# A change to a kernel

A Trainium2 kernel in raw Bass. Each change is traced through the code before it is run; then its result is given, and at the end why.

## The inputs

From the reference program:

~~~python
kernel_name = 'mk_flamingo_gated_d1_seqx_r8_686d32'
~~~

The reference program's inputs, by name, type and shape:

~~~text
x: float32 [16, 56, 256]
ctx_2048: float32 [16, 1500, 256]
mask_BxS2_ik0: int32 [16, 1500]
g_xattn: float32 [1]
g_ffn: float32 [1]
L0_xattn_Wq: float32 [256, 256]
L0_xattn_bq: float32 [256]
L0_xattn_Wk: float32 [256, 256]
L0_xattn_bk: float32 [256]
L0_xattn_Wv: float32 [256, 256]
L0_xattn_bv: float32 [256]
L0_xattn_Wo: float32 [256, 256]
L0_xattn_bo: float32 [256]
L0_xattn_ln_gamma: float32 [256]
L0_xattn_ln_beta: float32 [256]
L0_xattn_residual_scale: float32 []
L0_ffn_router_gate: float32 [8, 256]
L0_ffn_expert_gate_up: float32 [8, 256, 256]
L0_ffn_expert_down: float32 [8, 128, 256]
~~~

## The kernel

This version passes the check below. Lines that stand in the diff are not repeated here, as marked.

~~~python
from contextlib import ExitStack
import numpy as np
# ... lines 3 to 8 stand in the diff
AX_X = mybir.AxisListType.X
P = 128
B, S, H = 16, 56, 256
T = 1500
NH, HD = 16, 16
HALVES = H // P
CHUNKS = 3
CT = T // CHUNKS
TT = 125
TPC = CT // TT
# ... lines 19 to 24 stand in the diff
GROUPS = 4
SLOTS = NH // GROUPS
ACC = SLOTS * S
NE, FF = 8, 128
EPS_LN = 1e-5
CLIP = 50.0
E_HI, E_LO = float(np.exp(50.0)), float(np.exp(-50.0))
FMAX = float(np.finfo(np.float32).max)
LIM = 10000.0
def flamingo(nc, x_d, ctx_d, mask_d, gx_d, gf_d, wq_d, bq_d, wk_d, bk_d, wv_d, bv_d, wo_d, bo_d,
             gamma_d, beta_d, rs_d, router_d, gate_up_d, down_d, out_d):
    with ExitStack() as ctx:
        def sb(name, shape, dt=F32):
            return ctx.enter_context(nc.sbuf_tensor(name, shape, dt))
        def sem(name):
            return ctx.enter_context(nc.semaphore(name))
        def after(engine, semaphore, count):
            if isinstance(count, int) and count <= 0:
# ... lines 43 to 58 stand in the diff
        mask_i = sb("mask_i", [P, B * NT], I32)
        attend = sb("attend", [P, B * NT])
        mask_scale = sb("mask_scale", [P, NT])
        mask_bias = sb("mask_bias", [P, NT])
        x_sb = sb("x_sb", [P, RT, H])
# ... lines 64 to 90 stand in the diff
        V_BANK = 6
# ... lines 92 to 100 stand in the diff
        rows_ready = sem("rows_ready")
        t_mm, t_out = sem("t_mm"), sem("t_out")
# ... lines 103 to 109 stand in the diff
        epi = sem("epi")
        o_mm, o_out = sem("o_mm"), sem("o_out")
        r_mm, r_out, e_out = sem("r_mm"), sem("r_out"), sem("e_out")
        shifted = sem("shifted")
        gu_mm, silu_out, act_out = sem("gu_mm"), sem("silu_out"), sem("act_out")
        d_mm, d_out = sem("d_mm"), sem("d_out")
        y_done, stored = sem("y_done"), sem("stored")
        block = ctx.enter_context(nc.Block())
# ... lines 118 to 141 stand in the diff
        LATE = 16 * (GROUPS + 6)
        @block.gpsimd
        def _(pool):
            for tile, source in ((bq, bq_d), (bk, bk_d)):
                pool.dma_start(tile[:], source).then_inc(small_in, 16)
            pool.dma_start(mask_i[0:TT], mask_d).then_inc(small_in, 16)
# ... lines 148 to 171 stand in the diff
            def transposes(first):
                for r in range(RT):
                    pe.wait_ge(rows_ready, first + r + 1)
                    if first + r >= 2:
                        pe.wait_ge(t_out, first + r - 1)
                    for k in range(HALVES):
                        mm = nc.tensor.transpose(bank[:, (first + r) % 2, P * k:P * (k + 1)],
                                                 normed[:, r, P * k:P * (k + 1)], ident[:])
# ... lines 180 to 208 stand in the diff
                    after(pe, den_out, b)
# ... lines 210 to 219 stand in the diff
            def denominators(b):
                pe.wait_ge(acc_out, b + 1)
                nc.tensor.matmul(den, den_select[:], acc_sb[:], start=True, stop=True,
                                 skip_group_check=True).then_inc(den_mm, 1)
            def batch(b, first, last):
                for i in range(NT):
                    scores(b, i)
# ... lines 227 to 246 stand in the diff
                    if n:
                        pe.wait_ge(q_out, m + 1)
                    for k in range(HALVES):
                        mm = nc.tensor.matmul(bank[:, 2 + m, 0:HALF], wq[:, k, P * m:P * (m + 1)],
                                              rowsT[:, k, HALF * n:HALF * (n + 1)],
# ... lines 252 to 259 stand in the diff
            batch(B - 1, False, True)
            denominators(B - 1)
            pe.wait_ge(late_in, LATE)
            pe.wait_ge(epi, 3 * B)
            for r in range(RT):
                if r >= 2:
                    pe.wait_ge(o_out, r - 1)
                for slot in range(SLOTS):
                    mm = nc.tensor.matmul(bank[:, r % 2, 0:H], ctxn[:, slot, P * r:P * (r + 1)], wo[:, slot, :],
                                          start=(slot == 0), stop=(slot == SLOTS - 1))
                mm.then_inc(o_mm, 1)
            transposes(RT)
            pe.wait_ge(t_out, 2 * RT)
            for r in range(RT):
                for k in range(HALVES):
                    mm = nc.tensor.matmul(bank[:, 2, NE * r:NE * (r + 1)], rowsT[:, k, P * r:P * (r + 1)],
                                          router[:, k, :], start=(k == 0), stop=(k == HALVES - 1))
            mm.then_inc(r_mm, 1)
            def expert_in(e):
                for n in range(2):
                    step = 2 * e + n
                    if step >= 2:
                        pe.wait_ge(act_out, step - 1)
                    for g in range(2):
                        for k in range(HALVES):
                            mm = nc.tensor.matmul(bank[:, 4 + 2 * n + g, 0:HALF], gate_up[:, e, k, g, :],
                                                  rowsT[:, k, HALF * n:HALF * (n + 1)],
                                                  start=(k == 0), stop=(k == HALVES - 1))
                    mm.then_inc(gu_mm, 1)
            def expert_out(e):
                for r in range(RT):
                    step = RT * e + r
                    if r == 0:
                        pe.wait_ge(act_out, 2 * e + 1)
                    if r == RT // 2:
                        pe.wait_ge(act_out, 2 * e + 2)
                    if step >= 2:
                        pe.wait_ge(d_out, step - 1)
                    nc.tensor.matmul(bank[:, step % 2, 0:H], act[:, e % 2, P * r:P * (r + 1)], down[:, e, :],
                                     start=True, stop=True).then_inc(d_mm, 1)
            expert_in(0)
            for e in range(NE):
                if e + 1 < NE:
                    expert_in(e + 1)
                expert_out(e)
        @block.scalar
        def _(act_e):
# ... lines 307 to 340 stand in the diff
                    act_e.wait_ge(q_mm, 2 * n + m + 1)
                    nc.scalar.activation(qT[:, m, HALF * n:HALF * (n + 1)], bank[:, 2 + m, 0:HALF], ACT.Identity,
                                         bias=bq[:, m:m + 1]).then_inc(q_out, 1)
            batch(0, False)
            with act_e.Fori(1, B - 1) as b:
                batch(b, False)
            batch(B - 1, True)
            sqrt_var(1)
            sqrt_var(2)
            act_e.wait_ge(shifted, 1)
            nc.scalar.activation(probs[:], logits[:], ACT.Exp).then_inc(e_out, 1)
            for step in range(2 * NE):
                act_e.wait_ge(gu_mm, step + 1)
                if step >= 2:
                    act_e.wait_ge(act_out, step - 1)
                nc.scalar.activation(silu[:, step % 2, :], bank[:, 4 + 2 * (step % 2), 0:HALF],
                                     ACT.Silu).then_inc(silu_out, 1)
        @block.vector
        def _(dve):
            count = [0]
            def step(ins):
                count[0] += 1
                ins.then_inc(chain, 1)
                dve.wait_ge(chain, count[0])
            def clean(t, n):
                f, g, m = fix[:, 0:n], fix_neg[:, 0:n], finite[:, 0:n]
                step(nc.vector.tensor_scalar(f, t, 0.0, LIM, ALU.max, ALU.min))
                step(nc.vector.tensor_scalar(g, t, 0.0, -LIM, ALU.min, ALU.max))
                step(nc.vector.tensor_scalar(m, t, 0.0, 0.0, ALU.mult, ALU.is_equal))
                step(nc.vector.tensor_tensor(f, f, g, ALU.add))
                step(nc.vector.copy_predicated(f, m, t))
            def layernorm(src, dst, n):
                for r in range(RT):
                    step(nc.vector.bn_stats(stats[:, r, :], src[:, r, :]))
                for r in range(RT):
                    step(nc.vector.bn_aggr(moments[:, r, :], stats[:, r, :]))
                step(nc.vector.tensor_scalar(var_eps[:], moments[:, :, 1], EPS_LN, None, ALU.add))
                nc.vector.tensor_copy(newton[:], var_eps[:]).then_inc(var_ready, 1)
                dve.wait_ge(std_ready, n + 1)
                step(nc.vector.reciprocal(rstd[:], rstd[:]))
                step(nc.vector.tensor_tensor(newton[:], rstd[:], rstd[:], ALU.mult))
                step(nc.vector.tensor_tensor(newton[:], newton[:], var_eps[:], ALU.mult))
                step(nc.vector.tensor_scalar(newton[:], newton[:], -0.5, 1.5, ALU.mult, ALU.add))
                step(nc.vector.tensor_tensor(rstd[:], rstd[:], newton[:], ALU.mult))
# ... lines 385 to 399 stand in the diff
            nc.vector.tensor_copy(flat, fix[:]).then_inc(rows_ready, RT)
            copy_transposes(0)
            dve.wait_ge(small_in, SMALL)
# ... lines 403 to 425 stand in the diff
                after(dve, pv_mm, NT * b + i - NV + 1)
                nc.vector.tensor_tensor(v[i % NV][:, :, 0:HD],
# ... lines 428 to 437 stand in the diff
                nc.vector.tensor_copy(acc_sb[:], acc).then_inc(acc_out, 1)
            def den_copy(b):
                dve.wait_ge(den_mm, b + 1)
                nc.vector.tensor_copy(den_sb[:], den).then_inc(den_out, 1)
            def normalise(b):
                dve.wait_ge(den_out, b + 1)
                nc.vector.scalar_tensor_tensor(inv_den[:], den_sb[:], 1e-8, den_sb[:], ALU.mult,
                                               ALU.add).then_inc(epi, 1)
                dve.wait_ge(epi, 3 * b + 1)
                nc.vector.reciprocal(inv_den[:], inv_den[:]).then_inc(epi, 1)
                dve.wait_ge(epi, 3 * b + 2)
                nc.vector.tensor_tensor(ctxn[:, :, bass.ds(b * S, S)],
                                        acc_sb[:].rearrange("p (r s) -> p r s", r=SLOTS),
                                        inv_den[:].rearrange("p (r s) -> p r s", r=SLOTS),
                                        ALU.mult).then_inc(epi, 1)
            def batch(b, first, last):
                if not first:
                    acc_copy(b - 1)
                for i in range(NT):
# ... lines 457 to 471 stand in the diff
            batch(B - 1, False, True)
            acc_copy(B - 1)
            den_copy(B - 1)
            normalise(B - 1)
            dve.wait_ge(late_in, LATE)
            for r in range(RT):
                dve.wait_ge(o_mm, r + 1)
                nc.vector.tensor_tensor(normed[:, r, :], bank[:, r % 2, 0:H], bo[:], ALU.add).then_inc(o_out, 1)
            dve.wait_ge(o_out, RT)
            clean(flat, RT * H)
            step(nc.vector.tensor_scalar(flat, fix[:], rscale[:], None, ALU.mult))
            layernorm(normed, normed, 1)
            over_rows = [P, RT, H]
            step(nc.vector.tensor_tensor(normed[:], normed[:], gamma[:].unsqueeze(1).broadcast_to(over_rows), ALU.mult))
            step(nc.vector.tensor_tensor(normed[:], normed[:], beta[:].unsqueeze(1).broadcast_to(over_rows), ALU.add))
            dve.wait_ge(tanh_ready, 1)
            x_flat = x_sb[:].rearrange("p r h -> p (r h)")
            step(nc.vector.scalar_tensor_tensor(x_flat, flat, tanhs[:, 0:1], x_flat, ALU.mult, ALU.add))
            layernorm(x_sb, normed, 2)
            nc.vector.memset(y[:], 0.0).then_inc(rows_ready, RT)
            copy_transposes(RT)
            dve.wait_ge(r_mm, 1)
            by_row = [P, RT, NE]
            step(nc.vector.tensor_copy(logits[:], bank[:, 2, 0:RT * NE].rearrange("p (r e) -> p r e", r=RT)))
            step(nc.vector.tensor_reduce(row_max[:], logits[:], AX_X, ALU.max))
            nc.vector.tensor_tensor(logits[:], logits[:], row_max[:].unsqueeze(2).broadcast_to(by_row),
                                    ALU.subtract).then_inc(shifted, 1)
            dve.wait_ge(e_out, 1)
            step(nc.vector.tensor_reduce(row_sum[:], probs[:], AX_X, ALU.add))
            step(nc.vector.reciprocal(row_inv[:], row_sum[:]))
            step(nc.vector.tensor_tensor(probs[:], probs[:], row_inv[:].unsqueeze(2).broadcast_to(by_row), ALU.mult))
            pairs = [P, NE, NE]
            for r in range(RT):
                mine = probs[:, r, :].unsqueeze(2).broadcast_to(pairs)
                other = probs[:, r, :].unsqueeze(1).broadcast_to(pairs)
                step(nc.vector.tensor_tensor(above[:, r], other, mine, ALU.is_gt))
                step(nc.vector.tensor_tensor(ties[:, r], other, mine, ALU.is_equal))
                step(nc.vector.tensor_tensor(ties[:, r], ties[:, r], later_expert[:], ALU.mult))
            step(nc.vector.tensor_tensor(above[:], above[:], ties[:], ALU.add))
            step(nc.vector.tensor_reduce(weight[:], above[:], AX_X, ALU.add))
            step(nc.vector.tensor_scalar(weight[:], weight[:], 1.5, None, ALU.is_lt))
            step(nc.vector.tensor_tensor(weight[:], weight[:], probs[:], ALU.mult))
            step(nc.vector.tensor_reduce(row_sum[:], weight[:], AX_X, ALU.add))
            step(nc.vector.reciprocal(row_inv[:], row_sum[:]))
            step(nc.vector.tensor_tensor(weight[:], weight[:], row_inv[:].unsqueeze(2).broadcast_to(by_row), ALU.mult))
            def gate(e):
                for n in range(2):
                    s = 2 * e + n
                    dve.wait_ge(silu_out, s + 1)
                    if e >= 2:
                        dve.wait_ge(d_mm, RT * (e - 1))
                    nc.vector.tensor_tensor(act[:, e % 2, HALF * n:HALF * (n + 1)], silu[:, n, :],
                                            bank[:, 5 + 2 * n, 0:HALF], ALU.mult).then_inc(act_out, 1)
            gate(0)
            for e in range(NE):
                if e + 1 < NE:
                    gate(e + 1)
                for r in range(RT):
                    s = RT * e + r
                    dve.wait_ge(d_mm, s + 1)
                    after(dve, d_out, s - RT + 1)
                    nc.vector.scalar_tensor_tensor(y[:, r, :], bank[:, s % 2, 0:H], weight[:, r, e:e + 1], y[:, r, :],
                                                   ALU.mult, ALU.add).then_inc(d_out, 1)
            dve.wait_ge(d_out, NE * RT)
            nc.vector.scalar_tensor_tensor(flat, y[:].rearrange("p r h -> p (r h)"), tanhs[:, 1:2], x_flat,
                                           ALU.mult, ALU.add).then_inc(y_done, 1)
def kernel(x, ctx_2048, mask_BxS2_ik0, g_xattn, g_ffn, L0_xattn_Wq, L0_xattn_bq, L0_xattn_Wk, L0_xattn_bk,
           L0_xattn_Wv, L0_xattn_bv, L0_xattn_Wo, L0_xattn_bo, L0_xattn_ln_gamma, L0_xattn_ln_beta,
           L0_xattn_residual_scale, L0_ffn_router_gate, L0_ffn_expert_gate_up, L0_ffn_expert_down):
    import concourse.bacc as bacc
    from concourse.bass_utils import run_bass_kernel_spmd
    def rows_by_block(w):
        return np.asarray(w).T.reshape(HALVES, P, -1).transpose(1, 0, 2)
    ctx_l = np.asarray(ctx_2048).reshape(B, CHUNKS, CT, HALVES, P).transpose(0, 1, 4, 3, 2)
    mask_l = np.asarray(mask_BxS2_ik0).reshape(B * NT, TT).T
    wo_l = np.asarray(L0_xattn_Wo).T.reshape(SLOTS, GROUPS, HD, H).transpose(1, 2, 0, 3)
    gu_l = np.asarray(L0_ffn_expert_gate_up).reshape(NE, HALVES, P, FF, 2).transpose(2, 0, 1, 4, 3)
    arrays = {
# ... lines 550 to 556 stand in the diff
        "rs": np.asarray(L0_xattn_residual_scale).reshape(1),
        "router": rows_by_block(L0_ffn_router_gate), "gate_up": gu_l,
        "down": np.asarray(L0_ffn_expert_down).transpose(1, 0, 2),
    }
    arrays = {f"{k}_dram": np.ascontiguousarray(a) for k, a in arrays.items()}
    nc = bacc.Bacc("TRN2", target_bir_lowering=False, num_devices=1)
    args = [nc.dram_tensor(k, a.shape, mybir.dt.from_np(a.dtype), kind="ExternalInput").ap() for k, a in arrays.items()]
    args.append(nc.dram_tensor("out_dram", (ROWS, H), F32, kind="ExternalOutput").ap())
    flamingo(nc, *args)
    result = run_bass_kernel_spmd(nc, [arrays], core_ids=[0])
    return result.results[0]["out_dram"].reshape(B, S, H)
~~~

## The check

Each version is built for the chip and then run in the instruction-level simulator with its race detector on. The run must end, and the outputs must be finite and agree with the reference within bounds. A version can fail by a data race, a semaphore race, a deadlock, NaN or inf, wrong values, a read of memory that it has not written, or a refusal by the build. The simulator fills memory that was never written with NaN and refuses most reads of bytes that still belong to an earlier tile. The race detector takes semaphore waits and drains, with what follows from them, as order. Queue order serves between TensorE's matmuls and transposes, except in the row-tile case below; on another engine it does not order a compute instruction's write after an earlier compute instruction's read, whatever the distance. It also counts as data races, when nothing orders them, two engines on one PSUM bank and 32-partition quadrant, reads included; two matmuls from different row tiles of one tiling mode into one bank and quadrant; and two Pool instructions in which different Q7 cores both read or both write the same 16 partitions, the cores being counted from each operand's start partition. A wait on an engine's compute instruction covers its earlier compute instructions. Most reads of SBUF or PSUM bytes last written under another tensor's name are refused, padding included.

## Change 1, to the kernel above

~~~diff
--- before.py
+++ after.py
@@ -3,6 +3,8 @@
 import concourse.bass as bass
 from concourse import mybir
 F32 = mybir.dt.float32
+F32R = mybir.dt.float32r
+U8 = mybir.dt.uint8
 I32 = mybir.dt.int32
 ALU = mybir.AluOpType
 ACT = mybir.ActivationFunctionType
@@ -19,6 +21,9 @@
 NT = T // TT
 HH = NH // HALVES
 HALF = HH * S
+QG = 4
+QH = NH // QG
+QW = QH * S
 ROWS = B * S
 RT = ROWS // P
 NV, NP_ = 4, 3
@@ -43,16 +48,19 @@
                 return
             engine.wait_ge(semaphore, count)
         ident = sb("ident", [P, P])
-        head_mask = sb("head_mask", [P, HH])
+        head_of, head_mask = sb("head_of", [P, HH]), sb("head_mask", [P, QH])
         den_select = sb("den_select", [P, P])
         later_expert = sb("later_expert", [P, NE, NE])
         wq, wk, wv = (sb(n, [P, HALVES, H]) for n in ("wq", "wk", "wv"))
+        wk_hi, wk_lo, wv_hi, wv_lo = (sb(n, [P, HALVES, H], F32R) for n in ("wk_hi", "wk_lo", "wv_hi", "wv_lo"))
         wo = sb("wo", [P, SLOTS, H])
-        bq, bk = sb("bq", [P, HALVES]), sb("bk", [P, HALVES])
+        bq, bk = sb("bq", [P, HALVES]), sb("bk", [P // 2, QG])
         bv, bo, gamma, beta = (sb(n, [P, H]) for n in ("bv", "bo", "gamma", "beta"))
         router = sb("router", [P, HALVES, NE])
-        gate_up = sb("gate_up", [P, NE, HALVES, 2, FF])
-        down = sb("down", [P, NE, H])
+        q_or_ffn = sb("q_or_ffn", [P, 2 * QG * ROWS])
+        q_rep = [q_or_ffn[:, QG * ROWS * n:QG * ROWS * (n + 1)].rearrange("p (g r) -> p g r", g=QG) for n in range(2)]
+        gate_up = q_or_ffn[:, 0:NE * HALVES * 2 * FF].rearrange("p (e k g f) -> p e k g f", e=NE, k=HALVES, g=2)
+        down = q_or_ffn[:, NE * HALVES * 2 * FF:NE * (HALVES * 2 * FF + H)].rearrange("p (e h) -> p e h", e=NE)
         gates = sb("gates", [P, 3])
         tanhs = sb("tanhs", [P, 2])
         rscale = sb("rscale", [P, 1])
@@ -64,27 +72,28 @@
         normed = sb("normed", [P, RT, H])
         fix = sb("fix", [P, RT * H])
         fix_neg = sb("fix_neg", [P, RT * H])
-        finite = sb("finite", [P, RT * H], I32)
+        finite = sb("finite", [P, RT * H], U8)
         stats = sb("stats", [P, RT, 6])
         moments = sb("moments", [P, RT, 2])
         var_eps, rstd, newton = sb("var_eps", [P, RT]), sb("rstd", [P, RT]), sb("newton", [P, RT])
-        rowsT = sb("rowsT", [P, HALVES, ROWS])
-        qT = sb("qT", [P, HALVES, ROWS])
+        ctxn = sb("ctxn", [P, SLOTS, ROWS])
+        rowsT, qT = ctxn[:, 0:HALVES, :], ctxn[:, HALVES:2 * HALVES, :]
         ctxT = [sb(f"ctxT{c}", [P, HALVES, CT]) for c in range(CHUNKS)]
-        kT = [sb(f"kT{c}", [P, HALVES, CT]) for c in range(CHUNKS)]
-        qbd = sb("qbd", [P, HALVES, HH, S])
-        v = [sb(f"v{n}", [TT, NH, 2 * HD]) for n in range(NV)]
+        ctx_hi = [sb(f"ctx_hi{c}", [P, HALVES, CT], F32R) for c in range(CHUNKS)]
+        ctx_lo = [sb(f"ctx_lo{c}", [P, HALVES, CT], F32R) for c in range(CHUNKS)]
+        k_split = [sb(f"k_split{c}", [P, QG, CT], F32R) for c in range(CHUNKS)]
+        qbd = [sb(f"qbd_{n}", [P, QG, QH, S], F32R) for n in ("hi", "lo")]
+        v = [sb(f"v{n}", [TT, NH, HD + 1]) for n in range(NV)]
         p = [sb(f"p{n}", [TT, NH * S]) for n in range(NP_)]
         acc_sb, den_sb, inv_den = (sb(n, [P, ACC]) for n in ("acc_sb", "den_sb", "inv_den"))
-        ctxn = sb("ctxn", [P, SLOTS, ROWS])
         logits = sb("logits", [P, RT, NE])
         probs = sb("probs", [P, RT, NE])
         weight = sb("weight", [P, RT, NE])
         above, ties = sb("above", [P, RT, NE, NE]), sb("ties", [P, RT, NE, NE])
         row_max, row_sum, row_inv = sb("row_max", [P, RT]), sb("row_sum", [P, RT]), sb("row_inv", [P, RT])
         silu = sb("silu", [P, 2, HALF])
-        act = sb("act", [P, 2, ROWS])
-        y = sb("y", [P, RT, H])
+        act = fix_neg[:].rearrange("p (n r) -> p n r", n=2)
+        y = fix[:].rearrange("p (r h) -> p r h", r=RT)
         bank = ctx.enter_context(nc.psum_tensor("bank", [P, 8, 512], F32))
         S_BANK = [0, 2]
         K_BANK = 4
@@ -92,9 +101,14 @@
         ACC_BANK = 7
         acc = bank[:, ACC_BANK, 0:ACC]
         den = bank[:, ACC_BANK, 256:256 + ACC]
-        x_in, small_in, qk_in, v_in, late_in = (sem(n) for n in ("x_in", "small_in", "qk_in", "v_in", "late_in"))
+        x_in, small_in, late_in = (sem(n) for n in ("x_in", "small_in", "late_in"))
+        wq_in, wk_in, wv_in, bv_in = (sem(n) for n in ("wq_in", "wk_in", "wv_in", "bv_in"))
         ctx_in = [sem(f"ctx_in{c}") for c in range(CHUNKS)]
         consts = sem("consts")
+        w_hi, w_lo = sem("w_hi"), sem("w_lo")
+        hi_out, lo_out = sem("hi_out"), sem("lo_out")
+        q_hi, q_lo, q_here = sem("q_hi"), sem("q_lo"), sem("q_here")
+        acc_clear = sem("acc_clear")
         chain = sem("chain")
         var_ready, std_ready = sem("var_ready"), sem("std_ready")
         tanh_ready, wo_clear = sem("tanh_ready"), sem("wo_clear")
@@ -103,7 +117,7 @@
         q_mm, q_out, q_clean = sem("q_mm"), sem("q_out"), sem("q_clean")
         mask_ready, v_ones = sem("mask_ready"), sem("v_ones")
         qbd_clear, qbd_ready = sem("qbd_clear"), sem("qbd_ready")
-        k_mm, k_out = sem("k_mm"), sem("k_out")
+        k_mm, k_hi, k_lo = sem("k_mm"), sem("k_hi"), sem("k_lo")
         v_mm, v_out = sem("v_mm"), sem("v_out")
         s_mm, exp_out, p_out = sem("s_mm"), sem("exp_out"), sem("p_out")
         pv_mm, acc_out, den_mm, den_out = sem("pv_mm"), sem("acc_out"), sem("den_mm"), sem("den_out")
@@ -118,24 +132,32 @@
         @block.sync
         def _(sp):
             sp.dma_start(x_sb[:], x_d.rearrange("(r p) h -> p r h", p=P)).then_inc(x_in, 16)
-            sp.dma_start(wk[:], wk_d).then_inc(qk_in, 16)
+            sp.dma_start(wk[:], wk_d).then_inc(wk_in, 16)
             sp.dma_start(ctxT[0][:], ctx_d[0, 0]).then_inc(ctx_in[0], 16)
-            sp.dma_start(wq[:], wq_d).then_inc(qk_in, 16)
-            sp.dma_start(wv[:], wv_d).then_inc(v_in, 16)
-            sp.dma_start(bv[:], bv_d.partition_broadcast(P)).then_inc(v_in, 16)
+            sp.dma_start(wq[:], wq_d).then_inc(wq_in, 16)
+            sp.dma_start(wv[:], wv_d).then_inc(wv_in, 16)
+            sp.dma_start(bv[:], bv_d.partition_broadcast(P)).then_inc(bv_in, 16)
             for c in range(1, CHUNKS):
                 sp.dma_start(ctxT[c][:], ctx_d[0, c]).then_inc(ctx_in[c], 16)
+            for n, (ready, source) in enumerate(((q_hi, qT), (q_lo, fix_neg[:].rearrange("p (m r) -> p m r", m=HALVES)))):
+                sp.wait_ge(ready, 1)
+                for half in range(2):
+                    for copy in range(2):
+                        sp.dma_start(q_rep[n][64 * copy:64 * (copy + 1)].rearrange("p (m a) r -> p m a r", a=2)[:, :, half],
+                                     source[64 * half:64 * (half + 1)]).then_inc(q_here, 16)
             sp.wait_ge(wo_clear, 1)
             for j in range(GROUPS):
                 sp.dma_start(wo[2 * HD * j:2 * HD * j + HD], wo_d[j]).then_inc(late_in, 16)
             for tile, source in ((bo, bo_d), (gamma, gamma_d), (beta, beta_d)):
                 sp.dma_start(tile[:], source.partition_broadcast(P)).then_inc(late_in, 16)
-            for tile, source in ((router, router_d), (gate_up, gate_up_d), (down, down_d)):
-                sp.dma_start(tile[:], source).then_inc(late_in, 16)
+            sp.dma_start(router[:], router_d).then_inc(late_in, 16)
             with sp.Fori(1, B) as b:
                 for c in range(CHUNKS):
-                    sp.wait_ge(v_mm, (b - 1) * NT + TPC * (c + 1))
+                    sp.wait_ge(lo_out, (b - 1) * CHUNKS + c + 1)
                     sp.dma_start(ctxT[c][:], ctx_d[b, c]).then_inc(ctx_in[c], 16)
+            sp.wait_ge(qbd_ready, B)
+            sp.dma_start(gate_up, gate_up_d).then_inc(late_in, 16)
+            sp.dma_start(down, down_d).then_inc(late_in, 16)
             sp.wait_ge(y_done, 1)
             sp.dma_start(out_d.rearrange("(r p) h -> p r h", p=P), normed[:]).then_inc(stored, 16)
             sp.wait_ge(stored, 16)
@@ -148,24 +170,26 @@
             for n, source in enumerate((gx_d, gf_d, rs_d)):
                 pool.dma_start(gates[:, n:n + 1], source.partition_broadcast(P)).then_inc(small_in, 16)
             nc.gpsimd.memset(ident[:], 0.0).then_inc(consts, 1)
-            nc.gpsimd.memset(head_mask[:], 1.0).then_inc(consts, 1)
+            nc.gpsimd.memset(head_of[:], 1.0).then_inc(consts, 1)
             nc.gpsimd.memset(den_select[:], 0.0).then_inc(consts, 1)
             nc.gpsimd.memset(later_expert[:], 1.0).then_inc(consts, 1)
             nc.gpsimd.memset(wo[:], 0.0).then_inc(wo_clear, 1)
             pool.wait_ge(consts, 4)
             nc.gpsimd.affine_select(out=ident[:], in_=ident[:], compare_op=ALU.not_equal, fill=1.0, base=0,
                                     pattern=[[-1, P]], channel_multiplier=1).then_inc(consts, 1)
-            nc.gpsimd.affine_select(out=head_mask[:], in_=head_mask[:], compare_op=ALU.is_ge, fill=0.0, base=0,
+            nc.gpsimd.affine_select(out=head_of[:], in_=head_of[:], compare_op=ALU.is_ge, fill=0.0, base=0,
                                     pattern=[[-HD, HH]], channel_multiplier=1).then_inc(consts, 1)
             pool.wait_ge(consts, 6)
-            nc.gpsimd.affine_select(out=head_mask[:], in_=head_mask[:], compare_op=ALU.is_ge, fill=0.0, base=HD - 1,
+            nc.gpsimd.affine_select(out=head_of[:], in_=head_of[:], compare_op=ALU.is_ge, fill=0.0, base=HD - 1,
                                     pattern=[[HD, HH]], channel_multiplier=-1).then_inc(consts, 1)
+            pool.wait_ge(consts, 7)
+            nc.gpsimd.tensor_tensor(head_mask[:], head_of[:, 0:QH], head_of[:, QH:HH], ALU.add).then_inc(consts, 1)
             sel = den_select[:].rearrange("k (j m) -> k j m", j=GROUPS)
             nc.gpsimd.affine_select(out=sel, in_=sel, compare_op=ALU.not_equal, fill=1.0, base=-HD,
                                     pattern=[[-2 * HD, GROUPS], [0, 2 * HD]], channel_multiplier=1).then_inc(consts, 1)
             nc.gpsimd.affine_select(out=later_expert[:], in_=later_expert[:], compare_op=ALU.is_ge, fill=0.0,
                                     base=-1, pattern=[[1, NE], [-1, NE]], channel_multiplier=0).then_inc(consts, 1)
-        CONSTS = 9
+        CONSTS = 10
         SMALL = 16 * 6
         @block.tensor
         def _(pe):
@@ -180,29 +204,36 @@
                     mm.then_inc(t_mm, 1)
             def k_proj(b, c, m):
                 if m == 0:
-                    pe.wait_ge(ctx_in[c], 16 * b + 16)
-                after(pe, k_out, HALVES * (CHUNKS * b + c - 1) + m + 1)
-                for k in range(HALVES):
-                    mm = nc.tensor.matmul(bank[:, K_BANK + m, 0:CT], wk[:, k, P * m:P * (m + 1)],
-                                          ctxT[c][:, k, :], start=(k == 0), stop=(k == HALVES - 1))
+                    pe.wait_ge(hi_out, CHUNKS * b + c + 1)
+                    pe.wait_ge(lo_out, CHUNKS * b + c + 1)
+                after(pe, k_lo, QG * (CHUNKS * b + c - 1) + 2 * (m + 1))
+                terms = [(w, t, k) for w, t in ((wk_lo, ctx_hi), (wk_hi, ctx_lo), (wk_hi, ctx_hi)) for k in range(HALVES)]
+                for n, (w, t, k) in enumerate(terms):
+                    mm = nc.tensor.matmul(bank[:, K_BANK + m, 0:CT], w[:, k, P * m:P * (m + 1)], t[c][:, k, :],
+                                          start=(n == 0), stop=(n == len(terms) - 1))
                 mm.then_inc(k_mm, 1)
             def v_proj(b, i):
                 c, t0 = i // TPC, TT * (i % TPC)
                 after(pe, v_out, NT * b + i)
-                for k in range(HALVES):
-                    mm = nc.tensor.matmul(bank[0:TT, V_BANK, 0:H], ctxT[c][:, k, t0:t0 + TT], wv[:, k, :],
-                                          start=(k == 0), stop=(k == HALVES - 1))
+                terms = [(t, w, k) for t, w in ((ctx_lo, wv_hi), (ctx_hi, wv_lo), (ctx_hi, wv_hi)) for k in range(HALVES)]
+                for n, (t, w, k) in enumerate(terms):
+                    mm = nc.tensor.matmul(bank[0:TT, V_BANK, 0:H], t[c][:, k, t0:t0 + TT], w[:, k, :],
+                                          start=(n == 0), stop=(n == len(terms) - 1))
                 mm.then_inc(v_mm, 1)
             def scores(b, i):
                 c, t0 = i // TPC, TT * (i % TPC)
                 if i == 0:
                     pe.wait_ge(qbd_ready, b + 1)
-                for m in range(HALVES):
-                    if i % TPC == 0:
-                        pe.wait_ge(k_out, HALVES * (CHUNKS * b + c) + m + 1)
-                    after(pe, exp_out, HALVES * (NT * b + i - 2) + m + 1)
-                    nc.tensor.matmul(bank[0:TT, S_BANK[i % 2] + m, 0:HALF], kT[c][:, m, t0:t0 + TT],
-                                     qbd[:, m], start=True, stop=True).then_inc(s_mm, 1)
+                if i % TPC == 0:
+                    pe.wait_ge(k_lo, QG * (CHUNKS * b + c + 1))
+                after(pe, exp_out, NT * b + i - 1)
+                for g in range(QG):
+                    col = QW * (g % 2)
+                    for n in range(2):
+                        mm = nc.tensor.matmul(bank[0:TT, S_BANK[i % 2] + g // 2, col:col + QW],
+                                              k_split[c][:, g, t0:t0 + TT], qbd[n][:, g],
+                                              start=(n == 0), stop=(n == 1))
+                mm.then_inc(s_mm, 1)
             def p_v(b, i):
                 pe.wait_ge(v_out, NT * b + i + 1)
                 if i == 0:
@@ -210,10 +241,10 @@
                 for slot in range(SLOTS):
                     for j in range(GROUPS):
                         h = GROUPS * slot + j
-                        if h % HH == 0:
-                            pe.wait_ge(p_out, HALVES * (NT * b + i) + h // HH + 1)
-                        mm = nc.tensor.matmul(acc[2 * HD * j:2 * HD * (j + 1), S * slot:S * (slot + 1)],
-                                              v[i % NV][:, h, :], p[i % NP_][:, S * h:S * (h + 1)],
+                        if h == 0:
+                            pe.wait_ge(p_out, NT * b + i + 1)
+                        mm = nc.tensor.matmul(acc[2 * HD * j:2 * HD * j + HD + 1, S * slot:S * (slot + 1)],
+                                              v[i % NV][:, h, 0:HD + 1], p[i % NP_][:, S * h:S * (h + 1)],
                                               start=(i == 0 and slot == 0), stop=(i == NT - 1),
                                               skip_group_check=True)
                 mm.then_inc(pv_mm, 1)
@@ -227,20 +258,21 @@
                     v_proj(b, i)
                     if i == 0 and not first:
                         denominators(b - 1)
-                    c = i // TPC
-                    if i % TPC in (1, 2) and c + 1 < CHUNKS:
-                        k_proj(b, c + 1, i % TPC - 1)
+                    c = i // TPC + 1
+                    if i % TPC in (1, 2) and c < CHUNKS:
+                        k_proj(b, c, i % TPC - 1)
+                    elif i % TPC in (1, 2) and not last:
+                        k_proj(b + 1, 0, i % TPC - 1)
                     if i > 0:
                         p_v(b, i - 1)
-                if not last:
-                    for m in range(HALVES):
-                        k_proj(b + 1, 0, m)
                 p_v(b, NT - 1)
             pe.wait_ge(consts, CONSTS)
-            pe.wait_ge(qk_in, 32)
+            pe.wait_ge(w_hi, 2)
+            pe.wait_ge(w_lo, 2)
             k_proj(0, 0, 0)
             k_proj(0, 0, 1)
             transposes(0)
+            pe.wait_ge(wq_in, 16)
             pe.wait_ge(t_out, RT)
             for n in range(2):
                 for m in range(HALVES):
@@ -252,8 +284,8 @@
                                               start=(k == 0), stop=(k == HALVES - 1))
                     mm.then_inc(q_mm, 1)
             pe.wait_ge(q_out, 4)
-            pe.wait_ge(v_in, 32)
             pe.wait_ge(v_ones, NV)
+            pe.wait_ge(acc_clear, 1)
             batch(0, True, False)
             with pe.Fori(1, B - 1) as b:
                 batch(b, False, False)
@@ -307,34 +339,45 @@
             def sqrt_var(n):
                 act_e.wait_ge(var_ready, n + 1)
                 nc.scalar.activation(rstd[:], var_eps[:], ACT.Sqrt).then_inc(std_ready, 1)
-            def k_copy(b, c, m):
+            def k_high(b, c, m):
                 act_e.wait_ge(k_mm, HALVES * (CHUNKS * b + c) + m + 1)
-                after(act_e, s_mm, HALVES * (NT * (b - 1) + TPC * (c + 1)))
-                nc.scalar.activation(kT[c][:, m, :], bank[:, K_BANK + m, 0:CT], ACT.Identity,
-                                     bias=bk[:, m:m + 1]).then_inc(k_out, 1)
+                after(act_e, s_mm, NT * (b - 1) + TPC * (c + 1))
+                for a in range(2):
+                    g = 2 * m + a
+                    nc.scalar.activation(k_split[c][0:64, g, :], bank[64 * a:64 * (a + 1), K_BANK + m, 0:CT],
+                                         ACT.Identity, bias=bk[:, g:g + 1]).then_inc(k_hi, 1)
+            def ctx_high(b, c):
+                act_e.wait_ge(ctx_in[c], 16 * b + 16)
+                after(act_e, v_mm, (b - 1) * NT + TPC * (c + 1))
+                nc.scalar.copy(ctx_hi[c][:], ctxT[c][:]).then_inc(hi_out, 1)
             def exps(b, i):
                 after(act_e, pv_mm, NT * b + i - NP_ + 1)
                 if i == 0:
                     act_e.wait_ge(mask_ready, b + 1)
-                for m in range(HALVES):
-                    act_e.wait_ge(s_mm, HALVES * (NT * b + i) + m + 1)
-                    nc.scalar.activation(p[i % NP_][:, HALF * m:HALF * (m + 1)],
-                                         bank[0:TT, S_BANK[i % 2] + m, 0:HALF], ACT.Exp,
-                                         bias=mask_bias[0:TT, i:i + 1],
-                                         scale=mask_scale[0:TT, i:i + 1]).then_inc(exp_out, 1)
+                act_e.wait_ge(s_mm, NT * b + i + 1)
+                banks = bank[0:TT, S_BANK[i % 2]:S_BANK[i % 2] + HALVES, 0:HALF]
+                nc.scalar.activation(p[i % NP_][:].rearrange("t (m n) -> t m n", m=HALVES), banks, ACT.Exp,
+                                     bias=mask_bias[0:TT, i:i + 1],
+                                     scale=mask_scale[0:TT, i:i + 1]).then_inc(exp_out, 1)
             def batch(b, last):
                 for i in range(NT):
                     exps(b, i)
-                    c = i // TPC
-                    if i % TPC in (1, 2) and c + 1 < CHUNKS:
-                        k_copy(b, c + 1, i % TPC - 1)
-                if not last:
-                    for m in range(HALVES):
-                        k_copy(b + 1, 0, m)
+                    c = i // TPC + 1
+                    bb, c = (b, c) if c < CHUNKS else (b + 1, 0)
+                    if not (last and c == 0):
+                        if i % TPC == 0:
+                            ctx_high(bb, c)
+                        if i % TPC in (1, 2):
+                            k_high(bb, c, i % TPC - 1)
+            act_e.wait_ge(wk_in, 16)
+            nc.scalar.copy(wk_hi[:], wk[:]).then_inc(w_hi, 1)
+            ctx_high(0, 0)
+            act_e.wait_ge(wv_in, 16)
+            nc.scalar.copy(wv_hi[:], wv[:]).then_inc(w_hi, 1)
             act_e.wait_ge(small_in, SMALL)
             sqrt_var(0)
-            k_copy(0, 0, 0)
-            k_copy(0, 0, 1)
+            k_high(0, 0, 0)
+            k_high(0, 0, 1)
             nc.scalar.activation(tanhs[:], gates[:, 0:2], ACT.Tanh).then_inc(tanh_ready, 1)
             for n in range(2):
                 for m in range(HALVES):
@@ -385,15 +428,34 @@
                 for r in range(RT):
                     step(nc.vector.tensor_scalar(dst[:, r, :], src[:, r, :], moments[:, r, 0:1], rstd[:, r:r + 1],
                                                  ALU.subtract, ALU.mult))
+            def ctx_low(b, c):
+                dve.wait_ge(hi_out, CHUNKS * b + c + 1)
+                after(dve, v_mm, (b - 1) * NT + TPC * (c + 1))
+                nc.vector.tensor_tensor(ctx_lo[c][:], ctxT[c][:], ctx_hi[c][:].bitcast(F32),
+                                        ALU.subtract).then_inc(lo_out, 1)
+            def k_low(b, c, m):
+                after(dve, s_mm, NT * (b - 1) + TPC * (c + 1))
+                for a in range(2):
+                    g = 2 * m + a
+                    dve.wait_ge(k_hi, QG * (CHUNKS * b + c) + g + 1)
+                    nc.vector.scalar_tensor_tensor(k_split[c][64:128, g, :], bank[64 * a:64 * (a + 1), K_BANK + m, 0:CT],
+                                                   bk[:, g:g + 1], k_split[c][0:64, g, :].bitcast(F32),
+                                                   ALU.add, ALU.subtract).then_inc(k_lo, 1)
             def copy_transposes(first):
                 for r in range(RT):
                     dve.wait_ge(t_mm, first + r + 1)
                     nc.vector.tensor_copy(rowsT[:, :, P * r:P * (r + 1)],
                                           bank[:, (first + r) % 2, 0:H].rearrange("p (k n) -> p k n", k=HALVES)
                                           ).then_inc(t_out, 1)
+            nc.vector.memset(acc, 0.0).then_inc(acc_clear, 1)
             for n in range(NV):
                 nc.vector.memset(v[n][:], 1.0).then_inc(v_ones, 1)
             dve.wait_ge(x_in, 16)
+            for n, (low, raw, high) in enumerate(((wk_lo, wk, wk_hi), (wv_lo, wv, wv_hi))):
+                dve.wait_ge(w_hi, n + 1)
+                nc.vector.tensor_tensor(low[:], raw[:], high[:].bitcast(F32), ALU.subtract).then_inc(w_lo, 1)
+                if n == 0:
+                    ctx_low(0, 0)
             layernorm(x_sb, normed, 0)
             flat = normed[:].rearrange("p r h -> p (r h)")
             clean(flat, RT * H)
@@ -403,23 +465,29 @@
             step(nc.vector.tensor_copy(attend[0:TT], mask_i[0:TT]))
             step(nc.vector.tensor_scalar(attend[0:TT], attend[0:TT], 0.5, None, ALU.is_gt))
             step(nc.vector.tensor_scalar(rscale[:], gates[:, 2:3], 0.0, 0.3, ALU.max, ALU.min))
+            k_low(0, 0, 0)
+            k_low(0, 0, 1)
             dve.wait_ge(q_out, 4)
-            q_flat = qT[:].rearrange("p m r -> p (m r)")
+            q_flat = qT.rearrange("p m r -> p (m r)")
             clean(q_flat, HALVES * ROWS)
-            step(nc.vector.tensor_copy(q_flat, fix[:, 0:HALVES * ROWS]))
+            nc.vector.tensor_copy(q_flat.bitcast(F32R), fix[:]).then_inc(q_hi, 1)
+            dve.wait_ge(q_hi, 1)
+            nc.vector.tensor_tensor(fix_neg[:], fix[:], q_flat, ALU.subtract).then_inc(q_lo, 1)
+            dve.wait_ge(q_here, 16 * 8)
             dve.wait_ge(consts, CONSTS)
             def mask_of(b):
-                after(dve, exp_out, HALVES * NT * b)
+                after(dve, exp_out, NT * b)
                 cols = attend[0:TT, bass.ds(b * NT, NT)]
                 nc.vector.tensor_scalar(mask_scale[0:TT], cols, HD ** -0.5, None, ALU.mult)
                 nc.vector.tensor_scalar(mask_bias[0:TT], cols, 1.0, CLIP, ALU.subtract,
                                         ALU.mult).then_inc(mask_ready, 1)
             def build_qbd(b):
-                after(dve, s_mm, HALVES * NT * b)
-                for m in range(HALVES):
-                    q = qT[:, m, bass.ds(b * S, S)].unsqueeze(1).broadcast_to([P, HH, S])
-                    mask = head_mask[:].unsqueeze(2).broadcast_to([P, HH, S])
-                    mm = nc.vector.tensor_tensor(qbd[:, m], q, mask, ALU.mult)
+                after(dve, s_mm, NT * b)
+                for n in range(2):
+                    for g in range(QG):
+                        q = q_rep[n][:, g, bass.ds(b * S, S)].unsqueeze(1).broadcast_to([P, QH, S])
+                        mask = head_mask[:].unsqueeze(2).broadcast_to([P, QH, S])
+                        mm = nc.vector.tensor_tensor(qbd[n][:, g], q, mask, ALU.mult)
                 mm.then_inc(qbd_ready, 1)
             def v_copy(b, i):
                 dve.wait_ge(v_mm, NT * b + i + 1)
@@ -428,10 +496,9 @@
                                         bank[0:TT, V_BANK, 0:H].rearrange("t (h d) -> t h d", h=NH),
                                         bv[0:TT].rearrange("t (h d) -> t h d", h=NH), ALU.add).then_inc(v_out, 1)
             def p_clip(b, i):
-                for m in range(HALVES):
-                    dve.wait_ge(exp_out, HALVES * (NT * b + i) + m + 1)
-                    half = p[i % NP_][:, HALF * m:HALF * (m + 1)]
-                    nc.vector.tensor_scalar(half, half, E_HI, E_LO, ALU.min, ALU.max).then_inc(p_out, 1)
+                dve.wait_ge(exp_out, NT * b + i + 1)
+                tile = p[i % NP_][:]
+                nc.vector.tensor_scalar(tile, tile, E_HI, E_LO, ALU.min, ALU.max).then_inc(p_out, 1)
             def acc_copy(b):
                 dve.wait_ge(pv_mm, NT * (b + 1))
                 after(dve, epi, 3 * b)
@@ -457,15 +524,23 @@
                     v_copy(b, i)
                     if i == 0 and not first:
                         den_copy(b - 1)
+                    if i == NT - 1 and not last:
+                        build_qbd(b + 1)
                     p_clip(b, i)
                     if i == 1 and not first:
                         normalise(b - 1)
+                    c = i // TPC + 1
+                    bb, c = (b, c) if c < CHUNKS else (b + 1, 0)
+                    if not (last and c == 0):
+                        if i % TPC == 0:
+                            ctx_low(bb, c)
+                        if i % TPC in (1, 2):
+                            k_low(bb, c, i % TPC - 1)
                 if not last:
-                    build_qbd(b + 1)
                     mask_of(b + 1)
             build_qbd(0)
             mask_of(0)
-            dve.wait_ge(v_in, 32)
+            dve.wait_ge(bv_in, 16)
             batch(0, True, False)
             with dve.Fori(1, B - 1) as b:
                 batch(b, False, False)
@@ -550,7 +625,7 @@
         "x": np.asarray(x).reshape(ROWS, H), "ctx": ctx_l, "mask": mask_l,
         "gx": np.asarray(g_xattn), "gf": np.asarray(g_ffn),
         "wq": rows_by_block(L0_xattn_Wq), "bq": np.asarray(L0_xattn_bq).reshape(HALVES, P).T,
-        "wk": rows_by_block(L0_xattn_Wk), "bk": np.asarray(L0_xattn_bk).reshape(HALVES, P).T,
+        "wk": rows_by_block(L0_xattn_Wk), "bk": np.asarray(L0_xattn_bk).reshape(QG, P // 2).T,
         "wv": rows_by_block(L0_xattn_Wv), "bv": np.asarray(L0_xattn_bv),
         "wo": wo_l, "bo": np.asarray(L0_xattn_bo),
         "gamma": np.asarray(L0_xattn_ln_gamma), "beta": np.asarray(L0_xattn_ln_beta),
~~~

### Trace

1. The diff, in order.
 - Constants: F32R, U8, QG=4, QH=4, QW=224.
 - SBUF: `head_of`/`head_mask`, hi/lo weights, `bk` [64,4], and `q_or_ffn` holding `q_rep`, `gate_up` and `down`. `finite` becomes U8; `rowsT`/`qT` lie in `ctxn`. `ctx_hi`/`ctx_lo`, `k_split` and two `qbd` are new; `v` is 17 wide; `act` lies in `fix_neg`, `y` in `fix`.
 - Semaphores: split load semaphores, plus `w_*`, `hi_out`/`lo_out`, `q_hi`/`q_lo`/`q_here`, `acc_clear`, `k_hi`/`k_lo`.
 - SP: eight replication DMAs, a new wait in the context loop, late gate_up/down.
 - Pool: one add, CONSTS=10.
 - PE: three-term K and V products, scores in four groups of two matmuls, one `s_mm` per tile, M=17 in `p_v`, k_proj(b+1,0) moved inside the loop.
 - ACT: `k_high`, `ctx_high`, one two-bank Exp.
 - DVE: `ctx_low`, `k_low`, the q split, single clip, earlier `build_qbd`. Host: `bk` reshaped.

2. Space. Bytes per partition: constants 1328; raw weights 6144; split weights 8192; `wo` 4096; bq/bk 24; bv/bo/gamma/beta 4096; router 64; `q_or_ffn` 28672; gates/tanhs/rscale 24; masks 1632; x/normed/fix/fix_neg 28672; finite 1792; statistics 308; ctxn 14336; ctxT 12000; ctx_hi/lo 24000; k_split 24000; qbd 7168; v 4352; p 10752; acc/den/inv 2688; router results 672+3584+84; silu 3584. Total 192264. The Trainium skill's SBUF page gives about 208 KiB, 212992 bytes. It fits.

3. Pool count. Four memsets give 4; `ident` and the first `head_of` select give 6; the second select 7; the add 8; `sel` 9; `later_expert` 10. CONSTS=10 agrees. The add is preceded by `pool.wait_ge(consts, 7)`.

4. Does the head layout survive? `head_of[p,h]` is one for p//16 == h, h in 0..7. Adding columns 0:4 and 4:8 gives p//16 mod 4. `q_rep` group g=2m+half takes `source[64*half:64*(half+1)]`, block m, into both partition halves. `k_high` puts `bank[64*a:64*(a+1), K_BANK + m]` into g=2m+a. Head 4g+h lands at bank g//2, column 224*(g%2)+56h, which is p column 56*(4g+h). `bk` reshaped (4,64).T matches. Each contraction gives (k_hi+k_lo)·q_hi, then ·q_lo. Layout and arithmetic agree.

5. q split. `clean` fills all 1792 columns of `fix`. The copy writes rounded q into `qT` and raises `q_hi`; after `dve.wait_ge(q_hi, 1)` the subtract writes `fix_neg` and raises `q_lo`. SP waits for each before its four DMAs. Each DMA has partitions in dim 0, shape [64,2,896] on both sides. 2*2*2=8 DMAs, and `dve.wait_ge(q_here, 16 * 8)` covers them. Can SP be stuck there while DVE needs a load? DVE needs x, wk, ctxT[0], wv, bv, and through PE's q projection wq, all issued before; chunks 1 and 2 also. Closed.

6. Aliases. `ctxn` is first written by normalise(0) in batch 1. PE's rowsT reads ended with `q_out` 4, and qT's DMA and DVE readers with `q_here`. At the end, copy_transposes(RT) writes rowsT after DVE has waited `o_mm` up to 7, so the ctxn reads are over. `memset(y)` overwrites `fix`, whose last reader was a waited `step`. `act` overwrites `fix_neg`, whose last reader was likewise waited. gate_up+down need 6144 of 7168 floats, and their DMAs wait `qbd_ready` B, the last read of q_rep. The tensor name stays the same in every case. `late_in`: 4+3+1+2=10 DMAs, and LATE=160.

7. Context ring. Counts go (0,0),(0,1),(0,2),(1,0)…. `ctx_high(1,0)` at batch 0, i=8 waits `ctx_in[0]` 32 and `v_mm` 4. The SP refill waited `lo_out` 1, and `ctx_low(0,0)` had waited `hi_out` 1, so both readers of ctxT[0] are done. k_proj(0,0) precedes those four v_proj on PE, so `v_mm` covers it. Middle, b=7, c=1 at i=0: `v_mm` ≥ 72+8=80, batch 6's chunk 1, past. Last SP trip, b=15: `lo_out` 43, 44, 45, reached by ctx_low(14,2). ACT, DVE and PE all skip (16,0) in the last batch. v_proj has no context wait, but k_proj for its chunk comes earlier on PE and waits both counts. Closed.

8. K path. k_proj(b,c,m) waits `k_lo` 4*(3b+c-1)+2(m+1), the two halves of the same bank one chunk back; for (0,1,0) that is 2. Does DVE read a bank while ACT reads it? `k_low` for g waits `k_hi` for g, so DVE on partitions 0-63 may meet ACT on 64-127. The Trainium skill's PSUM page says different quadrants of one bank may be accessed together. For a=1 DVE waits again. Overwriting `k_split[c]` waits `s_mm` 12(b-1)+4(c+1): for (1,0) 4, for (0,2) nothing needed. Scores wait `k_lo` 4(3b+c+1), which also covers DVE's read of the lower half. `k_low` has one SBUF tensor and a `bk` scalar, both starting at partition 0. DVE waits `small_in` before its first `k_low`, and so does ACT before `k_high`.

9. Scores and Exp. PE at i waits `exp_out` 12b+i-1, that is exps(i-2), the same pair of banks. At b=0 the earlier users of banks 0-3 were drained by t_out 7 and q_out 4. Does `start=True` for g=1 spoil g=0 in the same bank? g=0 has both its matmuls before it, and the flag clears bits, not data. The Exp reads two banks in one instruction, which the Trainium skill's advanced page allows. exps(i) waits `pv_mm` 12b+i-2, freeing its p slot; mask_of(b) waits `exp_out` 12b.

10. Does the new order cycle? PE i=1: scores(1), v_proj(1) needs `v_out` of 0, k_proj(b,1,0) needs ctx_low, which DVE issues after p_clip(0), then p_v(0). ACT: exps(1), then k_high. DVE: v_copy(1), p_clip(1), then k_low. Each waits only for earlier work. At i=11 `build_qbd(b+1)` waits `s_mm` 12(b+1); PE issues scores(11) before the v_proj(11) that v_copy has already waited on. No cycle.

11. M=17 accumulation. acc_copy reads all 128 partitions; who writes rows 17-31 of each quadrant? `nc.vector.memset(acc, 0.0)`, with PE waiting `acc_clear`. By the PSUM page inactive rows keep their data. `start` at i=0, slot 0 clears bits, so the other slots overwrite first; `den` is drained before that by `after(pe, den_out, b)`. den_select takes row 32j+16, the ones column at index 16 of v. Rows 17-31 stay zero and meet zero rows of `wo`.

12. Operand legality. Every float32r operand is written through a float32r output: ACT copies, DVE subtracts, `k_high`, `k_low`, qbd. Moving widths are 500, 256 and 224, outputs start at partition 0. The stationary width of 125 and the U8 predicate of `copy_predicated` are not addressed: the Trainium skill does not say, so some risk of refusal or imprecision remains. The dropped lo·lo products are tiny.

13. No fault was found. The riskiest new access is DVE's read of the K banks beside ACT's, closed by `dve.wait_ge(k_hi, QG * (CHUNKS * b + c) + g + 1)`, with the other half in other quadrants. The forecast is a pass; the leftover doubt is a builder rule on float32r or the U8 mask.

Verdict before the run: it passes the check (chance of passing: 84 in 100).

### Result

The version passed the check.

## Why change 1 passed

A near version failed with a data race:

~~~text
RaceCondition: Serialization hazard (Pool instruction with Q7 core 4 reading SBUF partitions 64-79 then Pool instruction with Q7 core 0 reading SBUF partitions 64-79): the earlier instruction is Pool instruction #17 and engine Pool is only synchronized with Pool instructions through #14 when the current instruction issues; two Q7 cores both reading, or both writing, the same 16 SBUF partitions at the same time can corrupt data and hang the Pool engine (seen on trn2 hardware). Make the Pool engine wait for the earlier instruction's completion before it issues the current one.
Earlier instruction:
[cut]
~~~

From that version to this one (the hunks that bear on the fault; 3 others are left out):

~~~diff
--- before.py
+++ after.py
@@ -49,5 +49,5 @@
             engine.wait_ge(semaphore, count)
         ident = sb("ident", [P, P])
-        head_mask = sb("head_mask", [P, QH])
+        head_of, head_mask = sb("head_of", [P, HH]), sb("head_mask", [P, QH])
         den_select = sb("den_select", [P, P])
         later_expert = sb("later_expert", [P, NE, NE])
@@ -102,5 +102,6 @@
         acc = bank[:, ACC_BANK, 0:ACC]
         den = bank[:, ACC_BANK, 256:256 + ACC]
-        x_in, small_in, qk_in, v_in, late_in = (sem(n) for n in ("x_in", "small_in", "qk_in", "v_in", "late_in"))
+        x_in, small_in, late_in = (sem(n) for n in ("x_in", "small_in", "late_in"))
+        wq_in, wk_in, wv_in, bv_in = (sem(n) for n in ("wq_in", "wk_in", "wv_in", "bv_in"))
         ctx_in = [sem(f"ctx_in{c}") for c in range(CHUNKS)]
         consts = sem("consts")
@@ -132,9 +133,9 @@
         def _(sp):
             sp.dma_start(x_sb[:], x_d.rearrange("(r p) h -> p r h", p=P)).then_inc(x_in, 16)
-            sp.dma_start(wk[:], wk_d).then_inc(qk_in, 16)
+            sp.dma_start(wk[:], wk_d).then_inc(wk_in, 16)
             sp.dma_start(ctxT[0][:], ctx_d[0, 0]).then_inc(ctx_in[0], 16)
-            sp.dma_start(wq[:], wq_d).then_inc(qk_in, 16)
-            sp.dma_start(wv[:], wv_d).then_inc(v_in, 16)
-            sp.dma_start(bv[:], bv_d.partition_broadcast(P)).then_inc(v_in, 16)
+            sp.dma_start(wq[:], wq_d).then_inc(wq_in, 16)
+            sp.dma_start(wv[:], wv_d).then_inc(wv_in, 16)
+            sp.dma_start(bv[:], bv_d.partition_broadcast(P)).then_inc(bv_in, 16)
             for c in range(1, CHUNKS):
                 sp.dma_start(ctxT[c][:], ctx_d[0, c]).then_inc(ctx_in[c], 16)
@@ -170,5 +171,5 @@
                 pool.dma_start(gates[:, n:n + 1], source.partition_broadcast(P)).then_inc(small_in, 16)
             nc.gpsimd.memset(ident[:], 0.0).then_inc(consts, 1)
-            nc.gpsimd.memset(head_mask[:], 1.0).then_inc(consts, 1)
+            nc.gpsimd.memset(head_of[:], 1.0).then_inc(consts, 1)
             nc.gpsimd.memset(den_select[:], 0.0).then_inc(consts, 1)
             nc.gpsimd.memset(later_expert[:], 1.0).then_inc(consts, 1)
@@ -177,13 +178,11 @@
             nc.gpsimd.affine_select(out=ident[:], in_=ident[:], compare_op=ALU.not_equal, fill=1.0, base=0,
                                     pattern=[[-1, P]], channel_multiplier=1).then_inc(consts, 1)
-            for n in range(2):
-                rows = head_mask[64 * n:64 * (n + 1)]
-                nc.gpsimd.affine_select(out=rows, in_=rows, compare_op=ALU.is_ge, fill=0.0, base=0,
-                                        pattern=[[-HD, QH]], channel_multiplier=1).then_inc(consts, 1)
+            nc.gpsimd.affine_select(out=head_of[:], in_=head_of[:], compare_op=ALU.is_ge, fill=0.0, base=0,
+                                    pattern=[[-HD, HH]], channel_multiplier=1).then_inc(consts, 1)
+            pool.wait_ge(consts, 6)
+            nc.gpsimd.affine_select(out=head_of[:], in_=head_of[:], compare_op=ALU.is_ge, fill=0.0, base=HD - 1,
+                                    pattern=[[HD, HH]], channel_multiplier=-1).then_inc(consts, 1)
             pool.wait_ge(consts, 7)
-            for n in range(2):
-                rows = head_mask[64 * n:64 * (n + 1)]
-                nc.gpsimd.affine_select(out=rows, in_=rows, compare_op=ALU.is_ge, fill=0.0, base=HD - 1,
-                                        pattern=[[HD, QH]], channel_multiplier=-1).then_inc(consts, 1)
+            nc.gpsimd.tensor_tensor(head_mask[:], head_of[:, 0:QH], head_of[:, QH:HH], ALU.add).then_inc(consts, 1)
             sel = den_select[:].rearrange("k (j m) -> k j m", j=GROUPS)
             nc.gpsimd.affine_select(out=sel, in_=sel, compare_op=ALU.not_equal, fill=1.0, base=-HD,
@@ -191,5 +190,5 @@
             nc.gpsimd.affine_select(out=later_expert[:], in_=later_expert[:], compare_op=ALU.is_ge, fill=0.0,
                                     base=-1, pattern=[[1, NE], [-1, NE]], channel_multiplier=0).then_inc(consts, 1)
-        CONSTS = 11
+        CONSTS = 10
         SMALL = 16 * 6
         @block.tensor
@@ -372,8 +370,8 @@
                         if i % TPC in (1, 2):
                             k_high(bb, c, i % TPC - 1)
-            act_e.wait_ge(qk_in, 16)
+            act_e.wait_ge(wk_in, 16)
             nc.scalar.copy(wk_hi[:], wk[:]).then_inc(w_hi, 1)
             ctx_high(0, 0)
-            act_e.wait_ge(v_in, 16)
+            act_e.wait_ge(wv_in, 16)
             nc.scalar.copy(wv_hi[:], wv[:]).then_inc(w_hi, 1)
             act_e.wait_ge(small_in, SMALL)
~~~

The easiest place to break is the Pool mask building. The message supplies the rule: two Q7 cores that both read, or both write, the same 16 partitions need a wait between them; the description of the check adds that cores are counted from each operand's start partition. The tensors need not be the same.

The near version selected on `rows = head_mask[64 * n:64 * (n + 1)]`. For n=1 the operand starts at partition 64, so core 0 reads 64-79. The full-height select on `ident[:]` has core 4 reading 64-79, and nothing waits between the two. That is the reported pair (core 4, then core 0). The text of the message's earlier instruction is cut, but the select on `ident[:]` is the only Pool instruction before the `head_mask` selects whose core 4 reads 64-79, and `pool.wait_ge(consts, 7)` covers it before the second pair of selects.

This version builds `head_of` over all 128 partitions and folds it with `nc.gpsimd.tensor_tensor(head_mask[:], head_of[:, 0:QH], head_of[:, QH:HH], ALU.add)`. These operands start at partition 0, so core k always has partitions 16k to 16k+15. The waits on `consts` 6 and 7 order the chain.

A second risk went too, not run on its own. ACT waited `qk_in` 16 while the wk and wq loads both raised it, and `v_in` 16 likewise. The Trainium skill's DMA page says a shared count can be met by mixed completions. `wk_in` and `wv_in` now have one load each.

The trace in hindsight. Step 3 counted `consts` to 10 correctly but never asked which Q7 core reads which partitions, the very point on which the near version failed. Step 1 named "split load semaphores", and no later step tested why ACT may wait for 16. So the pass was forecast with the PSUM, ring and alias risks closed (steps 5 to 11), but with these two left open. The space sum of 192264 recounts. The pass settles step 12's doubts in the build and simulator: the 125-column float32r stationary operand and the U8 mask are accepted, and precision is within bounds. It settles nothing about the chip. No deciding line was left out.

To carry over. When Pool instructions are added or sliced by partition, count the Q7 cores from each operand's start partition and compare with every earlier Pool instruction not yet waited for, whatever its tensor; when a wait is lowered to part of a DMA semaphore's total, check that only the loads it counts can raise it by then.
